# A change to a kernel

A Trainium2 kernel in raw Bass. Each change is traced through the code before it is run; then its result is given, and at the end why.

## The inputs

From the reference program:

~~~python
kernel_name = 'mk_macaron_d1_jaxref_r8_542a7a'
_drawn_inputs = setup_inputs
def setup_inputs(seed: int=0):
    np.random.seed(seed)
    _w = jnp.asarray
    def _L0_attn_setup():
        import jax, jax.numpy as jnp
        import numpy as np
        B, L, D, H = (4, 128, 128, 16)
        HD = D // H
        MAX_LEN = 128
        SCALE = HD ** 0.5
        def _rel_idx(seq_len):
            r = jnp.arange(seq_len)
            dist = r[None, :] - r[:, None]
            return jnp.clip(dist, -MAX_LEN, MAX_LEN) + MAX_LEN
        key = jax.random.key(seed)
        ks = jax.random.split(key, 7)
        sd = 1.0 / np.sqrt(D)
        x = jax.random.normal(ks[0], (B, L, D), dtype=jnp.float32)
        Wq = jax.random.normal(ks[1], (D, D), dtype=jnp.float32) * sd
        Wk = jax.random.normal(ks[2], (D, D), dtype=jnp.float32) * sd
        Wv = jax.random.normal(ks[3], (D, D), dtype=jnp.float32) * sd
        Wo = jax.random.normal(ks[4], (D, D), dtype=jnp.float32) * sd
        pek = jax.random.normal(ks[5], (2 * MAX_LEN + 1, HD), dtype=jnp.float32) / np.sqrt(HD)
        pev = jax.random.normal(ks[6], (2 * MAX_LEN + 1, HD), dtype=jnp.float32) / np.sqrt(HD)
        return {'x': x, 'Wq': Wq, 'Wk': Wk, 'Wv': Wv, 'Wo': Wo, 'pek': pek, 'pev': pev}
    _L0_attn_in = _L0_attn_setup()
    def _L0_ffn_setup():
        import jax, jax.numpy as jnp
        import numpy as np
        B, S, D = (4, 512, 128)
        DD = 4 * D
        N_EXPERTS = 8
        CAPACITY = 1.0
        LN_EPS = 1e-05
        key = jax.random.key(seed)
        ks = jax.random.split(key, 8)
        s1 = 1.0 / np.sqrt(D)
        s2 = 1.0 / np.sqrt(DD)
        return {'x': jax.random.normal(ks[0], (B, S, D), jnp.float32), 'gate_w': jax.random.normal(ks[1], (N_EXPERTS, D), jnp.float32) * 0.02, 'ln_w': jnp.ones((D,), jnp.float32), 'ln_b': jnp.zeros((D,), jnp.float32), 'fc1s': jax.random.normal(ks[2], (N_EXPERTS, DD, D), jnp.float32) * s1, 'b1s': jax.random.normal(ks[3], (N_EXPERTS, DD), jnp.float32) * s1, 'fc2s': jax.random.normal(ks[4], (N_EXPERTS, D, DD), jnp.float32) * s2, 'b2s': jax.random.normal(ks[5], (N_EXPERTS, D), jnp.float32) * s2}
    _L0_ffn_in = _L0_ffn_setup()
    _d = {'L0_attn_x': _L0_attn_in['x'], 'L0_attn_Wq': _L0_attn_in['Wq'], 'L0_attn_Wk': _L0_attn_in['Wk'], 'L0_attn_Wv': _L0_attn_in['Wv'], 'L0_attn_Wo': _L0_attn_in['Wo'], 'L0_attn_pek': _L0_attn_in['pek'], 'L0_attn_pev': _L0_attn_in['pev'], 'L0_ffn_gate_w': _L0_ffn_in['gate_w'], 'L0_ffn_ln_w': _L0_ffn_in['ln_w'], 'L0_ffn_ln_b': _L0_ffn_in['ln_b'], 'L0_ffn_fc1s': _L0_ffn_in['fc1s'], 'L0_ffn_b1s': _L0_ffn_in['b1s'], 'L0_ffn_fc2s': _L0_ffn_in['fc2s'], 'L0_ffn_b2s': _L0_ffn_in['b2s']}
    _x0 = _d['L0_attn_x']
    _d['L0_attn_x'] = jax.random.normal(jax.random.fold_in(jax.random.key(seed), 1), (16, 256, 128), dtype=_x0.dtype)
    del _x0
    return _d
def setup_inputs(seed=0):
    import zlib
    import numpy as np
    out = dict(_drawn_inputs(seed))
    spreads = {'L0_ffn_ln_w': (1.0, 0.6), 'L0_ffn_ln_b': (0.0, 0.8)}
    factors = {'L0_ffn_b1s': 8.0, 'L0_ffn_b2s': 8.0}
    for name, (base, spread) in spreads.items():
        noise = np.random.default_rng([zlib.crc32(name.encode()), seed]).standard_normal(out[name].shape)
        drawn = base * np.exp(spread * noise) if base else spread * noise
        out[name] = jnp.asarray(drawn.astype(out[name].dtype))
    for name, factor in factors.items():
        out[name] = (out[name] * factor).astype(out[name].dtype)
    return out
~~~

## The kernel

This version passes the check below. Parts that the changes do not touch are left out, as marked.

~~~python
from contextlib import ExitStack
import concourse.bass as bass
from concourse import mybir
F32 = mybir.dt.float32
BF16 = mybir.dt.bfloat16
I32 = mybir.dt.int32
U32 = mybir.dt.uint32
ALU = mybir.AluOpType
ACT = mybir.ActivationFunctionType
AX = mybir.AxisListType
P = 128
class Tally:
    def __init__(self, sem):
        self.sem, self.n, self.base = sem, 0, 0
    def inc(self, instruction, by=1):
# ... lines 16 to 18 left out
    def now(self):
        return self.n + self.base if not isinstance(self.base, int) or self.base else self.n
def macaron_block(nc, x, wq, wk, wv, wo, pek, pev, gate_w, ln_w, ln_b, fc1s, b1s, fc2s, b2s, out):
    NB, L, D = x.shape
    E, FF, _ = fc1s.shape
    TOK = NB * L
    NT = TOK // P
    CAP = TOK // E
    NJ = CAP // P
    NC = FF // P
    ET = E * NT
# ... lines 30 to 36 stand in the diff
        def sem(name):
            return ctx.enter_context(nc.semaphore(name))
        ARENA = 52000
        arena = ctx.enter_context(nc.sbuf_tensor("arena", [P, ARENA], F32))
        psum = ctx.enter_context(nc.psum_tensor("banks", [P, 8, 512], F32))
        taken = [0]
        H, HD = 16, D // 16
# ... lines 44 to 51 left out
        PW = 384
        assert L == 2 * P and H * HD == D and TERMS * 2 * HD <= 96
        def place(words, at=None):
            at = taken[0] if at is None else at
            taken[0] = max(taken[0], at + words)
            assert taken[0] <= ARENA, taken[0]
            return arena[:, at:at + words], at
        ident, _ = place(P)
# ... lines 60 to 66 stand in the diff
        gwT, _ = place(E)
        b1T, _ = place(E * NC)
        b2_all = place(E * D)[0].rearrange("p (e d) -> p e d", e=E)
        lnw, _ = place(1)
        lnb, _ = place(1)
        wT = place(4 * D)[0].rearrange("p (w d) -> p w d", w=4)
        rel_k = place(PW // 2)[0].bitcast(BF16)
        parity = place(1)[0]
        stats = place(NT * 6)[0].rearrange("p (t s) -> p t s", s=6)
        mv = place(NT * 2)[0].rearrange("p (t s) -> p t s", s=2)
        vare, s0, r0, rstd = (place(NT)[0] for _ in range(4))
        x_sb, _ = place(NT * D)
        x_sb = x_sb.rearrange("p (t d) -> p t d", d=D)
# ... lines 80 to 82 left out
        hT = place(2 * NC * CAP)[0].rearrange("p (b c s) -> p b c s", b=2, c=NC)
        xnT, _ = place(NT * D)
        raw1 = place(E * FF)[0].rearrange("p (e c d) -> p e c d", e=E, c=NC)
        raw2 = place(E * FF)[0].rearrange("p (e f) -> p e f", e=E)
        zt = place(NT * GW)[0].rearrange("p (t g) -> p t g", g=GW)
# ... lines 88 to 100 stand in the diff
        score_t = place(2 * P)[0]
        cand, flip, seen = (place(1)[0].bitcast(I32) for _ in range(3))
        bits = place(UNROLL + 1)[0].bitcast(I32)
        lane_cnt = place(1)[0].bitcast(BF16)
# ... lines 105 to 118 stand in the diff
        q_st, at_q = place(2 * H * PT // 2)
        q_st = q_st.bitcast(BF16).rearrange("p (r h n) -> p r h n", r=2, h=H)
        k_st, at_k = place(2 * H * PT // 2)
        k_st = k_st.bitcast(BF16).rearrange("p (r h n) -> p r h n", r=2, h=H)
        v_all = place(NT * H * 9)[0].rearrange("p (t h n) -> p t h n", t=NT, h=H)
        v_pair = place(2 * 4 * H * 9)[0].rearrange("p (r t h n) -> p r t h n", r=2, t=4, h=H)
        rel_v = place(2 * P * HD)[0]
# ... lines 126 to 134 left out
        lane_i, lane_f = place(1)[0].bitcast(I32), place(1)[0]
# ... lines 136 to 139 left out
        an = place(NT * D, at_probs)[0].rearrange("p (t d) -> p t d", d=D)
        anT = place(NT * D, at_probs + NT * D)[0]
        k_part = place(2 * 3 * 256, at_probs + 2 * NT * D)[0].bitcast(BF16).rearrange("p (r w n) -> p r w n", r=2, w=3)
        QP = 3 * 512
        q_part = place(2 * QP)[0].bitcast(BF16).rearrange("p (r n) -> p r n", r=2)
        rest = place(2 * 512, at_probs + 2 * NT * D + 3072)[0].rearrange("p (r n) -> p r n", r=2)
# ... lines 146 to 148 left out
        LANES = NT // 2
        def by_token(a):
            return a.rearrange("p (h e l) -> p l h e", h=2, e=E)
        table = [nc.dram_tensor(f"table{n}", [TOK, GW], F32).ap() for n in range(2)]
# ... lines 153 to 155 left out
        qs = nc.dram_tensor("query_parts", [2, 3, HD, H, TOK], BF16).ap()
        ks = nc.dram_tensor("key_parts", [3, HD, H, TOK], BF16).ap()
        pv_ext = nc.dram_tensor("rel_v_extended", [PW, HD], F32).ap()
# ... lines 159 to 165 left out
        s_const = sem("constants_ready")
        s_dve = Tally(sem("vector_steps"))
        s_pool = Tally(sem("pool_steps"))
        s_act = Tally(sem("scalar_steps"))
        s_sqrt_in, s_sqrt = sem("variance_ready"), sem("root_ready")
        s_tr = sem("transposed_bank")
# ... lines 172 to 189 stand in the diff
        s_h, s_g = sem("fc1_ready"), sem("gelu_ready")
        s_o, s_os = sem("fc2_ready"), sem("out_scaled")
        s_sc = sem("scattered")
# ... lines 193 to 218 left out
        s_rel = [sem(f"relative_outputs_loaded{c}") for c in range(4)]
        s_turned = sem("relative_outputs_in_token_order")
        s_nat = sem("outputs_normalised")
# ... lines 222 to 229 stand in the diff
        NYB = E
# ... lines 231 to 239 stand in the diff
                pair(2 * i + 1, 1, i)
                pair(2 * i + 2, 0, i + 1)
            pair(NP - 1, 1, NP // 2 - 1)
# ... lines 243 to 261 left out
        def stacked(pr, r):
            for a, b in RUNS:
                for c in range(2):
                    lanes = slice((TERMS * c + a) * HD, (TERMS * c + b) * HD)
                    q = qs[c, Q_PART[a], 0:HD, :, bass.ds(pr * PT, PT)]
                    q = q.unsqueeze(0).to_broadcast([b - a, HD, H, PT])
# ... lines 268 to 280 left out
        def load_relative(engine, c):
            u = QT // 16
            src = r_dram[:, :, c * u:c * u + u].rearrange("(c d) h n -> d h c n", d=HD)
            for d in range(HD):
                engine.dma_start(o_rel[c][d:P:HD, :].rearrange("h (c u) -> h c u", c=16), src[d]).then_inc(s_rel[c], 16)
# ... lines 286 to 290 left out
        def tr_bank(k):
            return psum[:, TR[k % 2], :]
# ... lines 293 to 300 left out
        def _(sp):
            xr = x.rearrange("b l d -> (b l) d").rearrange("(t p) d -> p t d", p=P)
            for c in range(4):
                sp.dma_start(x_sb[:, 8 * c:8 * c + 8, :], xr[:, 8 * c:8 * c + 8, :]).then_inc(s_x[c], 16)
            sp.dma_start(logit[0:E, 0:D], gate_w).then_inc(s_par, 16)
            sp.dma_start(logit[0:E * NC, D:2 * D], b1s.rearrange("e (c p) -> (e c) p", p=P)).then_inc(s_par, 16)
            sp.dma_start(lnw, ln_w.unsqueeze(1)).then_inc(s_par, 16)
            sp.dma_start(lnb, ln_b.unsqueeze(1)).then_inc(s_par, 16)
            for i, w in enumerate((wq, wk, wv, wo)):
                sp.dma_start(hT[:, 0, i, 0:D], w).then_inc(s_par, 16)
            sp.dma_start(hT[:, 1, 0, 0:2 * HD].rearrange("p (t d) -> p t d", t=2),
                         pek[0:2 * P, :].rearrange("(t p) d -> p t d", p=P)).then_inc(s_par, 16)
            sp.dma_start(b2_all, b2s.unsqueeze(0).to_broadcast([P, E, D])).then_inc(s_b2, 16)
            sp.dma_start(pv_ext[0:P - 1, :], pev[0:1, :].to_broadcast([P - 1, HD])).then_inc(s_pe1, 16)
            sp.dma_start(pv_ext[P - 1:3 * P - 1, :], pev[0:2 * P, :]).then_inc(s_pe1, 16)
            def expert_layer(n):
                if n:
                    sp.wait_ge(s_wor, NT // 4)
                for h in range(2):
# ... lines 320 to 333 stand in the diff
                for c in range(2):
                    r = (TERMS * c + t) * HD
                    src = step_part if c else ext_part[:, :, 1:PW]
                    sp.dma_start(rel_k[r:r + HD, 0:PW - 2], src[:, K_PART[t], 0:PW - 2]).then_inc(s_rk, 16)
            def attention():
                sp.wait_ge(s_ffn, 1)
                xm = x_mid.rearrange("(t p) d -> p t d", p=P)
                for c in range(4):
                    sp.dma_start(x_sb[:, 8 * c:8 * c + 8, :], xm[:, 8 * c:8 * c + 8, :]).then_inc(s_x[c], 16)
                sp.dma_start(inv_dram[0:1, 0:P], ones_row[0:1, :]).then_inc(s_rst, 16)
                sp.wait_ge(s_pe1, 32)
                sp.dma_start(rel_v, bass.AP(pv_ext.tensor, 0, [[HD, P], [1, 2 * P * HD]])).then_inc(s_rv, 16)
# ... lines 346 to 361 left out
                def store_heads(i, before, b, q):
                    reach(sp, s_chr, value_chunks(before, i))
                    for j in range(4):
                        dst = o_dram[j:H:4, 0:HD + 1, bass.ds(b * L + q * P, P)].rearrange("g d n -> d g n")
                        sp.dma_start(dst, o_sb[32 * j:32 * j + HD + 1, i % 2]).then_inc(s_ost[i % 2], 16)
# ... lines 367 to 400 left out
        def _(pool):
            def step(i):
                s_pool.inc(i)
                pool.wait_ge(s_pool.sem, s_pool.now())
            step(pool.memset(ident, 0.0))
            pool.affine_select(out=ident, in_=ident, compare_op=ALU.not_equal, fill=1.0, base=0,
                               pattern=[[-1, P]], channel_multiplier=1).then_inc(s_const, 1)
            step(pool.memset(same_bf, 1.0))
            blocks = same_bf.rearrange("p (e l) -> p e l", e=E)
            step(pool.affine_select(out=blocks, in_=blocks, compare_op=ALU.is_ge, fill=0.0, base=0,
                                    pattern=[[-LANES, E], [0, LANES]], channel_multiplier=1))
            pool.affine_select(out=blocks, in_=blocks, compare_op=ALU.is_ge, fill=0.0, base=LANES - 1,
                               pattern=[[LANES, E], [0, LANES]], channel_multiplier=-1).then_inc(s_const, 1)
            pool.wait_ge(s_const, 2)
            pool.affine_select(out=before_bf, in_=same_bf, compare_op=ALU.is_gt, fill=0.0, base=0,
                               pattern=[[1, P]], channel_multiplier=-1).then_inc(s_const, 1)
# ... lines 417 to 427 stand in the diff
                               channel_multiplier=1).then_inc(s_const, 1)
            pool.wait_ge(s_const, 8)
            step(pool.memset(rel_k, 0.0))
            pool.affine_select(out=rel_k[96:P, :], in_=rel_k[96:P, :], compare_op=ALU.is_ge, fill=-BIG,
                               base=2 * P - 2, pattern=[[-1, PW]], channel_multiplier=1).then_inc(s_const, 1)
# ... lines 433 to 448 stand in the diff
                            out=rows[:, s, :], out_offset=None, in_=table[n],
                            in_offset=bass.IndirectOffsetOnAxis(ap=idx[:, s:s + 1], axis=0)).then_inc(s_rows[e], 16)
                def scatter(e):
# ... lines 452 to 454 left out
                    for j in range(NJ):
                        s = e * NJ + j
                        pool.indirect_dma_start(
                            out=total[n], out_offset=bass.IndirectOffsetOnAxis(ap=idx[:, s:s + 1], axis=0),
                            in_=osb[:, e % 2, j, :], in_offset=None, compute_op=ALU.add).then_inc(s_sc, 16)
# ... lines 460 to 474 left out
            def settled(semaphore, value):
                reach(pool, semaphore, value)
                pool.wait_ge(s_const, 9)
            def attention():
# ... lines 479 to 481 left out
                pool.tensor_copy(eye2[64:P, :], ident[64:P, 64:P]).then_inc(s_eye, 1)
# ... lines 483 to 492 left out
                def pair(pr, r, k):
                    first, last = isinstance(pr, int) and pr == 0, isinstance(pr, int) and pr == NP - 1
                    if first:
                        pool.wait_ge(s_vr, NT // 4)
# ... lines 497 to 531 left out
        def _(act):
# ... lines 533 to 537 left out
            def parameters():
# ... lines 539 to 541 left out
                nc.scalar.copy(ext[:, P - 1:3 * P - 1], tr_bank(0)[0:HD, P:3 * P])
                nc.scalar.copy(ext[:, 0:P - 1], tr_bank(0)[0:HD, P:P + 1].to_broadcast([HD, P - 1]))
                nc.scalar.copy(ext[:, 3 * P - 1:3 * P], tr_bank(0)[0:HD, P:P + 1]).then_inc(s_trf, 1)
# ... lines 545 to 549 left out
            def expert_layer(n):
# ... lines 551 to 557 left out
                    nc.scalar.copy(xnT[:, 512 * k:512 * k + 512], tr_bank(tr + k)).then_inc(s_trf, 1)
                    if k in (1, 3):
                        root(QUARTERS[(k + 3) // 2])
# ... lines 561 to 572 stand in the diff
                        nc.scalar.copy(w1T[:, k // 2, :], tr_bank(tr + NXB + k)).then_inc(s_trf, 1)
                    else:
                        nc.scalar.copy(w2T[:, k // 2, :, :],
                                       tr_bank(tr + NXB + k).rearrange("p (c d) -> p c d", c=NC)).then_inc(s_trf, 1)
                for e in range(E):
                    for c in range(NC):
# ... lines 579 to 582 left out
                        nc.scalar.activation(hT[:, e % 2, c, :], psum[:, H_B[k % 2], :], ACT.Gelu_apprx_tanh,
                                             bias=b1T[:, e * NC + c:e * NC + c + 1]).then_inc(s_g, 1)
                    if n == 0:
                        if e == 0:
                            act.wait_ge(s_tr, tr + NAB)
                            act.wait_ge(s_tab, 16)
                            act.wait_ge(s_const, 9)
                        nc.scalar.copy(q_words[96:P, 4 * e:4 * e + 4],
                                       parity[96:P, :].unsqueeze(1).to_broadcast([32, 4, PT // 2])).then_inc(s_parity, 1)
            def attention():
                def first_part(i):
# ... lines 594 to 596 left out
                    nc.scalar.copy(part_of(i, 0), psum[:, 2 + i % 2, :]).then_inc(s_p1, 1)
# ... lines 598 to 625 left out
                def exp(s, pr):
# ... lines 627 to 641 left out
                    nc.scalar.activation(dst, psum[:, 2 * r:2 * r + 2, :].rearrange("p u (h n) -> p u h n", h=H),
                                         ACT.Exp, scale=HD ** -0.5).then_inc(s_prob, 1)
# ... lines 644 to 666 left out
                for c in range(4):
                    act.wait_ge(s_rel[c], 16 * HD)
# ... lines 669 to 677 left out
        def _(pe):
            pe.wait_ge(s_const, 9)
# ... lines 680 to 688 left out
            def expert_layer(n):
# ... lines 690 to 695 left out
                def gate(k):
                    pe.wait_ge(s_trf, 2 + n * (NAB + NXB) + k + 1)
                    for t in range(4 * k, 4 * k + 4):
                        last = pe.matmul(psum[:, B_GATE, E * t:E * t + E], xnT[:, P * t:P * t + P], gwT,
                                         start=True, stop=True)
                    return last
                for k in range(NXB):
                    pe.wait_ge(s_xn, n * NXB + k + 1)
                    bank = bank_of(k)
                    for c in range(4):
                        last = pe.transpose(bank[:, P * c:P * c + P], xn[:, 4 * k + c, :], ident)
# ... lines 707 to 711 left out
                for h in range(2):
                    last = pe.transpose(psum[:, B_GATE, P * h:P * h + P], score[:, P * h:P * h + P], ident)
                last.then_inc(s_scT, 1)
                with pe.Fori(0, SCORE_BITS // UNROLL) as i:
                    for u in range(UNROLL):
                        pe.wait_ge(s_mask, i * UNROLL + (n * SCORE_BITS + u + 1))
                        pe.matmul(psum[:, B_CNT, 0:1], same_bf, lane_cnt[:, 0:1], start=True, stop=True).then_inc(s_cnt, 1)
                pe.wait_ge(s_pre, 2 * n + 1)
                pe.matmul(psum[:, B_CNT, 0:1], same_bf, lane_tot[:, 0:1], start=True, stop=True)
# ... lines 721 to 730 stand in the diff
                    for c in range(NC):
# ... lines 732 to 746 stand in the diff
                    for j in range(NJ):
                        last = pe.transpose(bank[:, P * j:P * j + P], rows[:, e * NJ + j, 0:D], ident)
                    last.then_inc(s_tr, 1)
                def first_half(e):
                    pe.wait_ge(s_yT, n * E + e + 1)
                    for c in range(NC):
# ... lines 753 to 755 left out
                        pe.matmul(psum[:, H_B[k % 2], :], w1T[:, e, P * c:P * c + P], yT[:, e % 2, :],
                                  start=True, stop=True).then_inc(s_h, 1)
                def second_half(e):
# ... lines 759 to 761 left out
                    for j in range(NJ):
                        o = psum[:, O_B[e % 2], P * j:P * j + P]
                        for c in range(NC):
                            last = pe.matmul(o, hT[:, e % 2, c, P * j:P * j + P], w2T[:, e, c, :],
# ... lines 766 to 776 left out
            def attention():
# ... lines 778 to 805 left out
                pe.wait_ge(s_vr, NT // 4)
# ... lines 807 to 829 left out
                def turn_maxima(s, pr):
# ... lines 831 to 834 left out
                    pe.transpose(psum[0:32, T_BANK, 0:P], m_turn[:, s % 3, :], ident).then_inc(s_tT, 1)
                def subtract_maxima(s, pr):
                    pe.wait_ge(s_row, NS * pr + s + 1)
                    later = SLOTS[s][2]
                    for u in range(2):
                        for g in range(H // 2):
                            col = g if later else H // 2 * u + g
# ... lines 842 to 912 left out
        def _(dve):
            v = nc.vector
            def step(i):
                s_dve.inc(i)
                dve.wait_ge(s_dve.sem, s_dve.now())
# ... lines 918 to 923 left out
            def variances(tiles=range(NT)):
# ... lines 925 to 928 left out
                v.tensor_scalar(vare[:, a], mv[:, a, 1], EPS, None, ALU.add).then_inc(s_sqrt_in, 1)
            roots = [0]
            def inverse_deviations(tiles=range(NT)):
                a = slice(tiles[0], tiles[-1] + 1)
# ... lines 933 to 935 left out
                step(v.tensor_tensor(r0[:, a], r0[:, a], vare[:, a], ALU.mult))
                step(v.tensor_tensor(r0[:, a], r0[:, a], s0[:, a], ALU.add))
                step(v.tensor_scalar(r0[:, a], r0[:, a], 0.5, None, ALU.mult))
                step(v.reciprocal(rstd[:, a], r0[:, a]))
            def normalise(src, dst, done, tiles=range(NT)):
                inverse_deviations(tiles)
                for t in tiles:
                    i = v.tensor_scalar(dst[:, t, 0:D], src[:, t, :], mv[:, t, 0:1], rstd[:, t:t + 1],
                                        ALU.subtract, ALU.mult)
                    if t % 4 == 3:
                        i.then_inc(done, 1)
            def parts_of_pek():
# ... lines 948 to 952 left out
                n = PW - 1
                step(v.tensor_tensor(step_rest[:, 0:n], ext[:, 0:n], ext[:, 1:PW], ALU.subtract))
                step(v.tensor_copy(step_part[:, 0, 0:n], step_rest[:, 0:n]))
# ... lines 956 to 964 stand in the diff
                            step(row_statistics(x_sb, tiles, True))
                            variances(tiles)
                        if c:
# ... lines 968 to 973 stand in the diff
                lv = logit.rearrange("p (t e) -> p t e", e=E)
                step(v.tensor_reduce(lmax, lg, AX.X, ALU.max))
                v.tensor_tensor(lv, lg, lmax.unsqueeze(2).to_broadcast([P, NT, E]),
                                ALU.subtract).then_inc(s_centred, 1)
                step(row_statistics(xn, range(NT // 2, NT)))
                dve.wait_ge(s_exp, n + 1)
                step(v.tensor_reduce(lsum, lv, AX.X, ALU.add))
                step(v.reciprocal(lsum, lsum))
                v.tensor_tensor(by_token(score), lv.rearrange("p (l h) e -> p l h e", h=2),
                                lsum.rearrange("p (l h) -> p l h", h=2).unsqueeze(3).to_broadcast([P, LANES, 2, E]),
                                ALU.mult).then_inc(s_scored, 1)
                variances()
                step(v.memset(cand, 1 << (SCORE_BITS - 1)))
# ... lines 987 to 989 left out
                v.scalar_tensor_tensor(out=neg_mean, in0=mv[:, :, 0], scalar=-1.0, in1=rstd, op0=ALU.mult,
                                       op1=ALU.mult).then_inc(s_zin, 1)
                dve.wait_ge(s_scT, n + 1)
                step(v.tensor_copy(score_t, psum[:, B_GATE, 0:2 * P]))
                cand_f = cand.bitcast(F32)
                PER = 3 * UNROLL + 1
                start = s_dve.n
                with dve.Fori(0, SCORE_BITS // UNROLL) as i:
                    s_dve.base = i * PER
                    for u in range(UNROLL):
                        v.tensor_scalar(mask_bf, score_t, cand_f, None, ALU.is_ge, ALU.add,
                                        accum_out=lane_cnt[:, 0:1]).then_inc(s_mask, 1)
                        step(v.tensor_tensor(seen, cand, bits[:, u + 1:u + 2], ALU.bitwise_xor))
                        dve.wait_ge(s_cnt, i * UNROLL + (n * SCORE_BITS + u + 1))
                        step(v.scalar_tensor_tensor(out=flip, in0=psum[:, B_CNT, 0:1], scalar=float(CAP),
                                                    in1=bits[:, u:u + 1], op0=ALU.is_lt, op1=ALU.mult))
                        step(v.tensor_tensor(cand, seen, flip, ALU.bitwise_xor))
                    step(v.tensor_scalar(bits, bits, UNROLL, None, ALU.logical_shift_right))
                assert s_dve.n - start == PER
                s_dve.base = 0
                s_dve.n = start + PER * (SCORE_BITS // UNROLL)
                v.tensor_scalar(gt_bf, score_t, cand_f, None, ALU.is_gt, ALU.add, accum_out=lane_tot[:, 0:1])
                v.tensor_scalar(eq_bf, score_t, cand_f, None, ALU.is_equal, ALU.add,
                                accum_out=lane_tot[:, 1:2]).then_inc(s_pre, 1)
                dve.wait_ge(s_pre, 2 * n + 1)
                step(v.tensor_tensor_scan(scan, carry, eq_bf, 0.0, ALU.mult, ALU.add))
                dve.wait_ge(s_prer, 2 * n + 1)
                step(v.tensor_copy(carry_at, psum[:, B_CNT, 1:2]))
                step(v.tensor_tensor(need, psum[:, B_CNT, 0:1], carry_at, ALU.add))
                step(v.tensor_scalar(need, need, -1.0, float(CAP), ALU.mult, ALU.add))
                step(v.scalar_tensor_tensor(out=sel_bf, in0=scan, scalar=need, in1=eq_bf, op0=ALU.is_le, op1=ALU.mult))
                step(v.tensor_tensor(sel_bf, sel_bf, gt_bf, ALU.add))
# ... lines 1022 to 1054 stand in the diff
                        dve.wait_ge(s_sc, 64 * (n * E + e - 1))
                    if n == 0 and e == 0:
                        dve.wait_ge(s_b2, 16)
                    step(v.tensor_tensor(osb[:, e % 2], psum[:, O_B[e % 2], :].rearrange("p (j d) -> p j d", j=NJ),
                                         b2_all[:, e].unsqueeze(1).to_broadcast([P, NJ, D]), ALU.add))
                    for j in range(NJ):
                        last = v.tensor_scalar(osb[:, e % 2, j, :], osb[:, e % 2, j, :],
                                               rows[:, e * NJ + j, D + e:D + e + 1], 0.5, ALU.mult, ALU.mult)
                    last.then_inc(s_os, 1)
                def rows_in(e):
# ... lines 1065 to 1070 left out
                    v.tensor_scalar(yT[:, e % 2, :], tr_bank(tr + k), lnw, lnb, ALU.mult, ALU.add).then_inc(s_yT, 1)
                rows_in(0)
                for e in range(1, E + 1):
                    if e < E:
                        rows_in(e)
                    if e >= 2:
                        scale(e - 2)
                scale(E - 1)
            def attention():
                dve.wait_ge(s_const, 7)
                step(v.tensor_copy(lane_i, iota_p))
# ... lines 1082 to 1137 left out
                def reduce_relative(i, pr, bank=O_BANK):
# ... lines 1139 to 1143 left out
                    v.tensor_tensor(r_tmp.rearrange("p (n q) -> p n q", q=4),
                                    psum[:, bank, :].rearrange("p (n q) -> p n q", q=4),
                                    own_q.unsqueeze(1).to_broadcast([P, P, 4]), ALU.mult).then_inc(s_rrd, 1)
                    dve.wait_ge(s_rrd, relative_chunks(pr, i))
                    u = 8 * (i in REL_LATER) + 4 * (i % 2)
                    v.tensor_reduce(r_sb[:, :, :, u:u + 4].rearrange("p h b u -> p u b h"),
                                    r_tmp.rearrange("p (u b h q) -> p u b h q", u=4, b=2, h=H),
                                    AX.X, ALU.add).then_inc(s_rr, 1)
# ... lines 1152 to 1175 left out
                def normalised(c):
# ... lines 1177 to 1179 left out
                    v.tensor_tensor(o_nat[c], o_nat[c], o_inv[c], ALU.mult).then_inc(s_nat, 1)
                def residual(c):
                    for k in (2 * c, 2 * c + 1):
                        dve.wait_ge(s_wo, k + 1)
                        xk = x_sb[:, 4 * k:4 * k + 4, :]
                        v.tensor_tensor(xk, xk, psum[:, WO_BANK[k % 2], :].rearrange("p (t d) -> p t d", t=4),
                                        ALU.add).then_inc(s_wor, 1)
# ... lines 1187 to 1233 left out
~~~

## The check

Each version is built for the chip and then run in the instruction-level simulator with its race detector on. The run must end, and the outputs must be finite and agree with the reference within bounds. A version can fail by a data race, a semaphore race, a deadlock, NaN or inf, wrong values, a read of memory that it has not written, or a refusal by the build. The simulator fills memory that was never written with NaN and refuses most reads of bytes that still belong to an earlier tile.

## Change 1, to the kernel above

~~~diff
--- before.py
+++ after.py
@@ -30,7 +30,6 @@
     GW = D + E
     EPS = 1e-5
     SCORE_BITS, UNROLL = 30, 5
-    LO, HI = 32, CAP // 32
     assert D == P and NJ == 4 and NT == 32 and E == 8 and NC == 4
     ctx = ExitStack()
     with ctx:
@@ -60,7 +59,9 @@
         ones_bf = place(P // 2)[0].bitcast(BF16)
         same_bf = place(P // 2)[0].bitcast(BF16)
         before_bf = place(P // 2)[0].bitcast(BF16)
-        tile_bf = place(ET // 2)[0].bitcast(BF16)
+        slots = place(CAP // 2)[0].bitcast(BF16)
+        own = place(2)[0]
+        tile_no = place(2)[0].bitcast(BF16).rearrange("p (h o) -> p h o", h=2)
         iota_p = place(1)[0]
         carry, _ = place(ET)
         ones_row, _ = place(P)
@@ -88,13 +89,16 @@
         rows, at_xn = place(E * NJ * GW)
         rows = rows.rearrange("p (s g) -> p s g", g=GW)
         xn = place(NT * D, at_xn)[0].rearrange("p (t d) -> p t d", d=D)
-        half_xn = hT.rearrange("p b c s -> p (b c s)")
         yT, _ = place(2 * CAP)
         yT = yT.rearrange("p (b s) -> p b s", b=2)
         osb, _ = place(2 * CAP)
         osb = osb.rearrange("p (b j d) -> p b j d", b=2, j=NJ)
-        hot_lo = place(ET * LO // 2)[0].bitcast(BF16).rearrange("p (a n) -> p a n", a=LO)
-        hot_hi = half_xn.bitcast(BF16).rearrange("p (w b n) -> p w b n", w=2, b=HI)
+        count_bf = place(ET // 2 * 2)[0].bitcast(BF16).rearrange("p (o n) -> p o n", o=2)
+        reached = place(CAP)[0].bitcast(BF16).rearrange("p (h s) -> p h s", h=2)
+        holder = place(CAP)[0].bitcast(BF16).rearrange("p (h s) -> p h s", h=2)
+        passed = place(E * CAP // 2)[0].bitcast(BF16).rearrange("p (e s) -> p e s", e=E)
+        bounds = place(3)[0]
+        res_scale, res_bias = place(NT)[0], place(NT)[0]
         lmax, lsum = place(NT)[0], place(NT)[0]
         logit, _ = place(ET)
         score, _ = place(ET)
@@ -105,14 +109,10 @@
         lane_tot = place(1)[0].bitcast(BF16)
         need, carry_at = place(1)[0], place(1)[0]
         mask_bf, gt_bf, eq_bf, sel_bf = (place(P)[0].bitcast(BF16) for _ in range(4))
-        scan, place_t = (place(2 * P)[0] for _ in range(2))
-        pos_i, lo_i, hi_i = (place(ET)[0].bitcast(I32) for _ in range(3))
-        lo_bf, hi_bf = (place(ET // 2)[0].bitcast(BF16) for _ in range(2))
+        scan = place(2 * P)[0]
         neg_mean = place(NT)[0]
-        idx_p, _ = place(E * HI)
-        idx_i = place(E * HI)[0].bitcast(I32)
-        idx = place(E * NJ)[0].bitcast(U32)
-        eqhi = place(ET * HI // 2)[0].bitcast(BF16).rearrange("p (b n) -> p b n", b=HI)
+        idx_words = place(E * NJ)[0]
+        idx, idx_i = idx_words.bitcast(U32), idx_words.bitcast(I32)
         taken[0] = PHASE
         probs, at_probs = place(3 * 2 * H * P)
         probs = probs.rearrange("p (k n q) -> p k n q", k=3, n=2 * H)
@@ -172,18 +172,16 @@
         s_trf = sem("transposed_bank_read")
         s_xn = sem("xn_ready")
         s_z = sem("table_rows_ready")
-        s_half, s_init = sem("half_xn_ready"), sem("residual_ready")
+        s_res, s_init = sem("residual_factors_ready"), sem("residual_ready")
         s_zin = sem("row_statistics_ready")
         s_scored, s_scT = sem("scores_ready_by_expert"), sem("scores_transposed")
-        s_q, s_qT = sem("places_ready"), sem("places_transposed")
-        s_eqhi, s_hot_t = sem("high_places_ready"), sem("tile_numbers_placed")
+        s_hold, s_rank, s_pass = sem("slot_holders_ready"), sem("slot_counts_ready"), sem("passed_tokens_ready")
         s_logit = sem("logits_ready")
         s_centred = sem("logits_centred")
         s_exp = sem("exp_ready")
         s_mask, s_cnt = sem("mask_counted"), sem("counts_ready")
         s_pre, s_prer = sem("prefix_asked"), sem("prefix_ready")
-        s_hot, s_idx = sem("one_hots_ready"), sem("index_sums_ready")
-        s_idxi, s_idxd = sem("indices_ready"), sem("indices_spread")
+        s_idx, s_idxi = sem("index_sums_ready"), sem("indices_ready")
         s_tab, s_acc = sem("table_stored"), sem("residual_stored")
         s_rows = [sem(f"rows_gathered{e}") for e in range(E)]
         s_yT = sem("yT_ready")
@@ -222,8 +220,8 @@
         s_wo, s_wor = sem("output_projected"), sem("output_added")
         block = ctx.enter_context(nc.Block())
         TR = (0, 1)
-        B_GATE, B_CNT, B_IDX = 2, 3, 3
-        H_B, O_B = (4, 5), (6, 7)
+        B_GATE, B_CNT, B_IDX = 2, 3, 2
+        H_B, O_B, RANK_B = (4, 5), (6, 7), (4, 5, 6, 7)
         NWB = 2 * E
         NXB = NT // 4
         NAB = NWB + NXB
@@ -231,9 +229,9 @@
         TRN = NWB + NXB + NYB
         ext = osb.rearrange("p b j d -> p (b j d)")[0:HD, 0:PW]
         ext_rest = osb.rearrange("p b j d -> p (b j d)")[0:HD, PW:2 * PW]
-        step_rest = hot_lo.rearrange("p a n -> p (a n)").bitcast(F32)[0:HD, 0:PW]
+        step_rest = passed.rearrange("p e s -> p (e s)").bitcast(F32)[0:HD, 0:PW]
         ext_part = yT.rearrange("p b s -> p (b s)").bitcast(BF16)[0:HD, 0:3 * PW].rearrange("p (w n) -> p w n", w=3)
-        step_part = hot_lo.rearrange("p a n -> p (a n)")[0:HD, 2 * PW:5 * PW].rearrange("p (w n) -> p w n", w=3)
+        step_part = passed.rearrange("p e s -> p (e s)")[0:HD, 2 * PW:5 * PW].rearrange("p (w n) -> p w n", w=3)
         def in_pairs(engine, pair):
             pair(0, 0, 0)
             with engine.Fori(0, NP // 2 - 1) as i:
@@ -320,14 +318,10 @@
                     es = slice(4 * h, 4 * h + 4)
                     sp.dma_start(raw1[:, es], fc1s[es].rearrange("e (c p) d -> p e c d", p=P)).then_inc(s_raw, 16)
                     sp.dma_start(raw2[:, es], fc2s[es].rearrange("e d f -> d e f")).then_inc(s_raw, 16)
+                sp.wait_ge(s_z, 2 * n + 2)
+                sp.dma_start(table[n].rearrange("(t p) g -> p t g", p=P), zt).then_inc(s_tab, 16)
                 sp.wait_ge(s_init, n + 1)
                 sp.dma_start(total[n].rearrange("(t p) d -> p t d", p=P), x_sb).then_inc(s_acc, 16)
-                sp.wait_ge(s_z, 2 * n + 2)
-                sp.dma_start(table[n].rearrange("(t p) g -> p t g", p=P), zt).then_inc(s_tab, 16)
-                sp.wait_ge(s_idxi, n + 1)
-                for r in range(4):
-                    sp.dma_start(idx[32 * r:32 * r + 32, :],
-                                 idx_i[0:32, 32 * r:32 * r + 32].bitcast(U32)).then_inc(s_idxd, 16)
             sp.wait_ge(s_ext, 2)
             sp.wait_ge(s_const, 9)
             for t in range(TERMS):
@@ -417,11 +411,11 @@
             pool.memset(ones_bf, 1.0).then_inc(s_const, 1)
             pool.memset(ones_row, 1.0).then_inc(s_const, 1)
             step(pool.memset(carry, 1.0))
-            step(pool.iota(pos_i.rearrange("p (h e l) -> p h e l", h=2, e=E), pattern=[[1, 2], [0, E], [2, LANES]], base=0,
-                           channel_multiplier=0))
-            pool.tensor_copy(tile_bf, pos_i).then_inc(s_const, 1)
-            step(pool.iota(lo_i[:, 0:1], pattern=[[0, 1]], base=0, channel_multiplier=1))
-            pool.tensor_copy(iota_p, lo_i[:, 0:1]).then_inc(s_const, 1)
+            numbers = zt.rearrange("p t g -> p (t g)")[:, 0:CAP + 1].bitcast(I32)
+            step(pool.iota(numbers[:, 0:CAP], pattern=[[1, CAP]], base=-(CAP // 2), channel_multiplier=0))
+            pool.tensor_copy(slots, numbers[:, 0:CAP]).then_inc(s_const, 1)
+            step(pool.iota(numbers[:, CAP:CAP + 1], pattern=[[0, 1]], base=0, channel_multiplier=1))
+            pool.tensor_copy(iota_p, numbers[:, CAP:CAP + 1]).then_inc(s_const, 1)
             step(pool.memset(parity, 0.0))
             pool.affine_select(out=parity[96:P, :].bitcast(BF16), in_=parity[96:P, :].bitcast(BF16),
                                compare_op=ALU.not_equal, fill=1.0, base=0, pattern=[[-1, 2]],
@@ -433,16 +427,9 @@
             def expert_layer(n):
                 pool.wait_ge(s_scored, n + 1)
                 pool.tensor_copy(zt[:, :, D:GW].rearrange("p (l h) e -> p l h e", h=2), by_token(score)).then_inc(s_z, 1)
-                pool.wait_ge(s_half, n + 1)
-                pool.tensor_tensor(x_sb.rearrange("p t d -> p (t d)"), x_sb.rearrange("p t d -> p (t d)"),
-                                   half_xn, ALU.add).then_inc(s_init, 1)
-                pool.wait_ge(s_eqhi, n + 1)
-                pool.wait_ge(s_init, n + 1)
-                pool.tensor_tensor(hot_hi[:, 0], eqhi, tile_bf.unsqueeze(1).to_broadcast([P, HI, ET]),
-                                   ALU.mult).then_inc(s_hot_t, 1)
-                pool.wait_ge(s_idxd, 64 * (n + 1))
                 pool.wait_ge(s_tab, 16 * (n + 1))
                 def gather(e):
+                    pool.wait_ge(s_idxi, n * E + e + 1)
                     for j in range(NJ):
                         s = e * NJ + j
                         pool.indirect_dma_start(
@@ -561,12 +548,16 @@
                 act.wait_ge(s_centred, n + 1)
                 nc.scalar.activation(logit, logit, ACT.Exp).then_inc(s_exp, 1)
                 root(ALL)
-                nc.scalar.activation(half_xn, xn.rearrange("p t d -> p (t d)"), ACT.Copy, scale=0.5).then_inc(s_half, 1)
                 act.wait_ge(s_zin, n + 1)
                 for t in range(NT):
                     last = nc.scalar.activation(zt[:, t, 0:D], xn[:, t, :], ACT.Identity,
                                                 bias=neg_mean[:, t:t + 1], scale=rstd[:, t:t + 1])
                 last.then_inc(s_z, 1)
+                act.wait_ge(s_res, n + 1)
+                for t in range(NT):
+                    last = nc.scalar.activation(x_sb[:, t, :], x_sb[:, t, :], ACT.Identity,
+                                                bias=res_bias[:, t:t + 1], scale=res_scale[:, t:t + 1])
+                last.then_inc(s_init, 1)
                 for k in range(NWB):
                     act.wait_ge(s_tr, tr + NXB + k + 1)
                     if k % 2 == 0:
@@ -721,10 +712,30 @@
                 pe.matmul(psum[:, B_CNT, 1:2], before_bf, lane_tot[:, 1:2], start=True, stop=True).then_inc(s_prer, 1)
                 pe.wait_ge(s_pre, 2 * n + 2)
                 pe.matmul(psum[:, B_CNT, 2:3], before_bf, lane_tot[:, 0:1], start=True, stop=True).then_inc(s_prer, 1)
-                pe.wait_ge(s_q, n + 1)
-                for h in range(2):
-                    last = pe.transpose(psum[:, B_GATE, P * h:P * h + P], place_t[:, P * h:P * h + P], ident)
-                last.then_inc(s_qT, 1)
+                def passed_of(e):
+                    pair_of = slice(32 * (e // 2), 32 * (e // 2) + 32)
+                    if e >= len(RANK_B):
+                        pe.wait_ge(s_pass, n * E + e - len(RANK_B) + 1)
+                    for h in range(2):
+                        last = pe.matmul(psum[:, RANK_B[e % len(RANK_B)], :], count_bf[pair_of, e % 2, P * h:P * h + P],
+                                         holder[pair_of, h, :], start=(h == 0), stop=(h == 1))
+                    last.then_inc(s_rank, 1)
+                def index_of(e):
+                    pair_of = slice(32 * (e // 2), 32 * (e // 2) + 32)
+                    pe.wait_ge(s_pass, n * E + e + 1)
+                    for j in range(NJ):
+                        o = psum[:, B_IDX, NJ * e + j:NJ * e + j + 1]
+                        pe.matmul(o, passed[:, e, P * j:P * j + P], ones_bf[:, 0:1], start=True, stop=False)
+                        for h in range(2):
+                            last = pe.matmul(o, holder[pair_of, h, P * j:P * j + P], tile_no[pair_of, h, e % 2:e % 2 + 1],
+                                             start=False, stop=(h == 1))
+                    last.then_inc(s_idx, 1)
+                pe.wait_ge(s_hold, n + 1)
+                passed_of(0)
+                for e in range(E):
+                    if e + 1 < E:
+                        passed_of(e + 1)
+                    index_of(e)
                 pe.wait_ge(s_raw, 64 * (n + 1))
                 for k in range(NWB):
                     bank, e = bank_of(NXB + k), k // 2
@@ -732,15 +743,6 @@
                         src = raw2[:, e, P * c:P * c + P] if k % 2 else raw1[:, e, c, :]
                         last = pe.transpose(bank[:, P * c:P * c + P], src, ident)
                     last.then_inc(s_tr, 1)
-                pe.wait_ge(s_hot, n + 1)
-                pe.wait_ge(s_hot_t, n + 1)
-                for e in range(E):
-                    for t in range(NT):
-                        col = (t % 2) * P + e * LANES + t // 2
-                        last = pe.matmul(psum[0:LO, B_IDX, 2 * HI * e:2 * HI * e + 2 * HI],
-                                         hot_lo[:, :, col], hot_hi[:, :, :, col],
-                                         start=(t == 0), stop=(t == NT - 1))
-                last.then_inc(s_idx, 1)
                 def turn_rows(e):
                     pe.wait_ge(s_rows[e], 64 * (n + 1))
                     bank = bank_of(NWB + NXB + e)
@@ -956,9 +958,23 @@
                 step(v.tensor_tensor(step_rest[:, 0:n], step_rest[:, 0:n], step_part[:, 0, 0:n], ALU.subtract))
                 step(v.tensor_copy(step_part[:, 1, 0:n], step_rest[:, 0:n]))
                 v.tensor_tensor(step_part[:, 2, 0:n], step_rest[:, 0:n], step_part[:, 1, 0:n], ALU.subtract).then_inc(s_ext, 1)
+            def slot_constants():
+                dve.wait_ge(s_const, 7)
+                step(v.tensor_copy(cand, iota_p))
+                v.tensor_scalar(flip, cand, 4, 1, ALU.logical_shift_right, ALU.bitwise_and)
+                step(v.tensor_scalar(seen, cand, LANES - 1, 8, ALU.bitwise_and, ALU.logical_shift_left))
+                v.tensor_copy(carry_at, seen)
+                step(v.tensor_copy(own[:, 1:2], flip))
+                step(v.tensor_scalar(own[:, 0:1], own[:, 1:2], -1.0, 1.0, ALU.mult, ALU.add))
+                for h in range(2):
+                    for o in range(2):
+                        last = v.tensor_scalar(tile_no[:, h, o:o + 1], carry_at, float(P * h), own[:, o:o + 1],
+                                               ALU.add, ALU.mult)
+                step(last)
             def expert_layer(n):
                 tr = 2 + n * TRN + (NXB if n else 0)
                 if not n:
+                    slot_constants()
                     for c in range(5):
                         if c < 4:
                             tiles = range(8 * c, 8 * c + 8)
@@ -968,6 +984,9 @@
                             normalise(x_sb, xn, s_xn, range(8 * c - 8, 8 * c))
                     parts_of_pek()
                 dve.wait_ge(s_xn, (n + 1) * NXB)
+                v.tensor_scalar(res_scale, rstd, 0.5, 1.0, ALU.mult, ALU.add)
+                v.scalar_tensor_tensor(out=res_bias, in0=mv[:, :, 0], scalar=-0.5, in1=rstd, op0=ALU.mult,
+                                       op1=ALU.mult).then_inc(s_res, 1)
                 row_statistics(xn, range(NT // 2))
                 dve.wait_ge(s_logit, n + 1)
                 lg = psum[:, B_GATE, 0:ET].rearrange("p (t e) -> p t e", e=E)
@@ -1022,33 +1041,32 @@
                 step(v.tensor_tensor_scan(scan, carry, sel_bf, 0.0, ALU.mult, ALU.add))
                 v.tensor_copy(lane_tot[:, 0:1], scan[:, 2 * P - 1:2 * P]).then_inc(s_pre, 1)
                 dve.wait_ge(s_prer, 2 * n + 2)
-                step(v.tensor_copy(carry_at, psum[:, B_CNT, 2:3]))
-                v.scalar_tensor_tensor(out=place_t, in0=scan, scalar=carry_at, in1=sel_bf, op0=ALU.add,
-                                       op1=ALU.mult).then_inc(s_q, 1)
-                dve.wait_ge(s_qT, n + 1)
-                step(v.tensor_scalar(pos_i, psum[:, B_GATE, 0:ET], -1.0, None, ALU.add))
-                v.tensor_scalar(lo_i, pos_i, LO - 1, None, ALU.bitwise_and)
-                step(v.tensor_scalar(hi_i, pos_i, 5, None, ALU.arith_shift_right))
-                v.tensor_copy(lo_bf, lo_i)
-                step(v.tensor_copy(hi_bf, hi_i))
-                for b in range(HI):
-                    last = v.tensor_scalar(eqhi[:, b, :], hi_bf, float(b), None, ALU.is_equal)
-                last.then_inc(s_eqhi, 1)
+                step(v.tensor_scalar(bounds[:, 0:1], psum[:, B_CNT, 2:3], -(CAP / 2), None, ALU.add))
+                ends = scan.rearrange("p (h n) -> p h n", h=2)[:, :, P - 1]
+                step(v.tensor_scalar(bounds[:, 1:3], ends, bounds[:, 0:1], None, ALU.add))
+                for o in range(2):
+                    v.tensor_scalar(count_bf[:, o, :], scan, bounds[:, 0:1], own[:, o:o + 1], ALU.add, ALU.mult)
+                for h in range(2):
+                    last = v.tensor_scalar(reached[:, h, :], slots, bounds[:, h:h + 1], None, ALU.is_ge)
+                step(last)
+                for h in range(2):
+                    last = v.scalar_tensor_tensor(out=holder[:, h, :], in0=slots, scalar=bounds[:, h + 1:h + 2],
+                                                  in1=reached[:, h, :], op0=ALU.is_lt, op1=ALU.mult)
+                last.then_inc(s_hold, 1)
+                def passed_of(e):
+                    dve.wait_ge(s_rank, n * E + e + 1)
+                    v.tensor_tensor(passed[:, e, :], psum[:, RANK_B[e % len(RANK_B)], :], slots,
+                                    ALU.is_le).then_inc(s_pass, 1)
+                def index_of(e):
+                    dve.wait_ge(s_idx, n * E + e + 1)
+                    v.tensor_copy(idx_i[:, NJ * e:NJ * e + NJ], psum[:, B_IDX, NJ * e:NJ * e + NJ]).then_inc(s_idxi, 1)
                 if not n:
                     dve.wait_ge(s_rk, 16 * 2 * TERMS)
-                for a in range(LO):
-                    v.tensor_scalar(hot_lo[:, a, :], lo_bf, float(a), None, ALU.is_equal)
-                dve.wait_ge(s_eqhi, n + 1)
-                dve.wait_ge(s_init, n + 1)
-                v.tensor_scalar(hot_hi[:, 1], eqhi, iota_p, None, ALU.mult).then_inc(s_hot, 1)
-                dve.wait_ge(s_idx, n + 1)
-                si = psum[0:LO, B_IDX, 0:2 * HI * E].rearrange("p (e w b) -> p e w b", e=E, w=2)
-                ip = idx_p[0:LO, :].rearrange("p (e b) -> p e b", e=E)
-                step(v.tensor_copy(ip, si[:, :, 1, :]))
-                step(v.scalar_tensor_tensor(out=ip, in0=si[:, :, 0, :], scalar=float(P), in1=ip,
-                                            op0=ALU.mult, op1=ALU.add))
-                v.tensor_copy(idx_i[0:LO, :].rearrange("p (r e j) -> p r e j", r=4, e=E),
-                              idx_p[0:LO, :].rearrange("p (e j r) -> p r e j", e=E, j=NJ)).then_inc(s_idxi, 1)
+                passed_of(0)
+                for e in range(E):
+                    if e + 1 < E:
+                        passed_of(e + 1)
+                    index_of(e)
                 def scale(e):
                     dve.wait_ge(s_o, n * E + e + 1)
                     if e >= 2:
~~~

### Trace

1. Hunks in order.
- `LO, HI` removed.
- `tile_bf` replaced by `slots` (512 bf16), `own`, `tile_no` [P,2,2].
- `half_xn`, `hot_lo`, `hot_hi` removed; new `count_bf` [P,2,256], `reached`, `holder` [P,2,512], `passed` [P,8,512], `bounds`, `res_scale`, `res_bias`.
- `idx`, `idx_i` become two views of `idx_words`.
- Semaphores `s_res`, `s_hold`, `s_rank`, `s_pass` added; `s_half`, `s_q`, `s_qT`, `s_eqhi`, `s_hot_t`, `s_hot`, `s_idxd` removed.
- `B_IDX` moves from 3 to 2 (equal to `B_GATE`); `RANK_B = (4, 5, 6, 7)`.
- `step_rest`, `step_part` now alias `passed`.
- SP stores the table before the residual; index-spreading DMAs go.
- Pool builds `slots`, `iota_p` through scratch in `zt`; the residual add goes; `gather(e)` waits on `s_idxi`.
- ScalarE rescales `x_sb` in place.
- PE gains `passed_of`, `index_of`; the one-hot matmuls go.
- VectorE gains `slot_constants`, the residual factors, `bounds`, `holder`, `passed_of`, `index_of`.

2. Bank 2 as index bank. PE `index_of(e)` writes `psum[:, B_IDX, NJ * e + j]` after `pe.wait_ge(s_pass, n * E + e + 1)` and raises `s_idx`. VectorE `index_of(e)` waits on `s_idx` and reads columns `4e..4e+3` of that bank. For n = 0 the VectorE order is `passed_of(0)`, `passed_of(1)`, `index_of(0)`, `passed_of(2)`, `index_of(1)`, and so on.
- e = 0: PE writes columns 0..3 at `s_pass >= 1`. Earlier reads of bank 2 (`lg`, the copy into `score_t`) are stepped or behind stepped work before `s_hold`; ordered.
- e = 1: PE writes columns 4..7 at `s_pass >= 2`. That increment comes from VectorE `passed_of(1)`, which precedes VectorE `index_of(0)`, the read of columns 0..3. PE's other wait, in `passed_of(2)`, applies only for `e >= 4`.
- e = 4: PE `passed_of(5)` waits `s_pass >= 2`; `index_of(4)` waits `s_pass >= 5`, raised just before VectorE `index_of(3)` reads columns 12..15.
- e = 7: PE writes 28..31 at `s_pass >= 8`, raised before the read of 24..27.

Does anything keep the PE write of expert e+1 away from the read of expert e? PE never waits on `s_idxi`. Both accesses cover all 128 partitions, so all four quadrants. The Trainium skill, "PSUM — Partial Sum Buffer", states that a TensorE write and a VectorE read in one bank and quadrant collide even at disjoint columns, and asks for a guard by bank, not by address. Seven unordered pairs per layer follow, the first at e = 0 against e = 1. The removed code had one `s_idx` increment after all matmuls and then read. This is a bank conflict.

3. Accumulation in bank 2. Each column runs `start=True`, then two adds, before the next column starts; matmuls complete in program order per the Trainium skill, "TensorE: Matmul & The Clock Gate". A later `start=True` clears bits only, so finished columns keep their data.

4. Rank banks. PE `passed_of(e)` writes bank 4 + e % 4; VectorE reads it after `s_rank >= e + 1`. Reuse: e = 4 rewrites bank 4 after `s_pass >= 1`; e = 7 rewrites bank 7 after `s_pass >= 4`. Both match the reader. The fc1 and fc2 matmuls come after PE's `s_pass >= 8`. For n = 1 the last attention use of banks 4 to 7 is in lines left out.

5. PE operands. `pair_of` gives start partitions 0, 32, 64, 96 for both operands, K = 32, output 512 fp32, one bank: within the tile positions that the tensor page cited in step 3 lists. `index_of` puts a K = 128 matmul and two K = 32 matmuls into one column; the K = 128 one spans the rows of the K = 32 tile. Experts e and e+1 change row tile at odd e, with a K = 128 matmul between them in bank 2, and different rank banks. Whether the builder or detector objects to this mix the Trainium skill does not say; it stays a smaller risk.

6. Values. Lane p holds expert p // 16, lane l = p % 16, column h·128 + q, token 256·l + 128·h + q. `seen = (p & 15) << 8` gives 256·l; `tile_no` adds 128·h, masked by `own`, where `flip = (p >> 4) & 1` is the expert's parity. 128·t with t ≤ 31 is exact in bf16. `slots` runs −256..255 and counts −256..256, exact in bf16. `holder[h]` is 1 where `bounds[h] <= slot < bounds[h+1]`, one (lane, h) per slot of an expert. The other expert of the pair is zeroed in `count_bf` and `tile_no`. `passed` counts positions whose inclusive count is ≤ slot, which is q. Slot 0 held by lane 3, h = 1, q = 5 gives 768 + 128 + 5 = 901. Residual: x·(1 + 0.5·rstd) − 0.5·mean·rstd equals x + 0.5·xn. The arithmetic holds.

7. Residual factors. `rstd` is written under `step`, `mv` before it; `s_xn >= (n+1)·NXB` orders the reads of `x_sb` by `normalise`. The read of `mv` is followed by `variances()`, which rewrites `mv` on the same engine; part of its body is left out. `res_scale` has no increment, and `s_res` rides on the next instruction of the same in-order queue. ScalarE waits `s_res`, then raises `s_init` for SP. Ordered.

8. `slot_constants`. `s_const` counts: ident 1, same 2, before 3, ones 4 and 5, slots 6, `iota_p` 7; `wait_ge(s_const, 7)` fits the constant used in `attention`. `cand` is stepped before its reads; the step on `seen` covers `flip`; `carry_at` is covered by the step on `own[:, 1:2]`. `count_bf` reads stepped `bounds`, `reached` is stepped before `holder`, and `count_bf` precedes `s_hold`.

9. Scratch in `zt`. Pool reads `numbers` up to `s_const` 7. ScalarE writes `zt` after `s_zin`, raised by VectorE after its wait for 7. Pool's own `zt` copy waits `s_scored`. Closed by that chain.

10. Alias of `passed`. `step_part` ends at bf16 column 1920 of 4096. VectorE waits `s_rk >= 16 * 2 * TERMS` before `passed_of(0)`, so the loads into `rel_k` have landed.

11. Removed waits. `gather(e)` now waits `s_idxi >= n·8 + e + 1` for its four columns. `hT` no longer aliases `half_xn`, so dropping `s_init` on VectorE costs nothing visible. `rows` aliases `xn`: gathers follow `s_tab`, which follows ScalarE's `zt` writes that read `xn`. The wait of scatter on `s_acc` is left out. SP's reordered waits form no cycle: `s_z` precedes `s_init` on ScalarE. Space shrinks by about 4000 words in this phase.

12. Weighing. Values, counts and aliases close. The one fault followed to its end is step 2: from e = 1 of the first expert layer PE writes bank 2 while VectorE may read the previous expert's columns, with no ordering on any schedule. The bytes are disjoint, so a pass needs a detector that ignores banks. The mixed tiles of step 5 rank second. The forecast is a data race by PSUM bank conflict.

Verdict before the run: it fails with a data race (chance of passing: 30 in 100).

### Result

The version failed with a data race.

~~~text
PsumBankConflict: PSUM bank conflict (core 0): DVE READ(banks) and the earlier PE WRITE(banks) both use PSUM bank 2, partitions 0-31, and nothing orders them: the earlier instruction is PE instruction #135 and engine DVE is only synchronized with PE instructions through #123.
Prior Instruction I-2202 :  PE Matmult out=[dt.float32@banks_set+1031:[[4096, 128], [1, 1]]] in=[dt.bfloat16@arena_set+256:[[104000, 128], [1, 1]], dt.bfloat16@arena_set+88544:[[104000, 128], [1, 128]]] start_tensor_calc=True stop_tensor_calc=False tile_size=(128, 128) tile_position=(0, 0) 
Current Instruction I-8834 : DVE TensorCopy wait:S[index_sums_ready]>=1 out=[dt.int32@arena_set+47584:[[52000, 128], [1, 4]]] in=[dt.float32@banks_set+1024:[[4096, 128], [1, 4]]]  update:S[indices_ready]++1
~~~

## Trying a fix

Step 2 found this at e = 0 against e = 1: PE #135 writes offset 1031, bank 2 column 7, while DVE reads columns 0..3 knowing PE only through #123. PE's `index_of` needs the previous expert's `s_idxi`; waiting there keeps the banks and the rank look-ahead.

~~~diff
--- before.py
+++ after.py
@@ -724,4 +724,5 @@
                     pair_of = slice(32 * (e // 2), 32 * (e // 2) + 32)
                     pe.wait_ge(s_pass, n * E + e + 1)
+                    pe.wait_ge(s_idxi, n * E + e)
                     for j in range(NJ):
                         o = psum[:, B_IDX, NJ * e + j:NJ * e + j + 1]
~~~

Each write of bank 2 now follows the completed copy of the previous expert's columns, in both layers; the first wait, for 0, is free. No cycle forms: the copy for expert e - 1 needs `s_rank` up to e + 1 and `s_idx` up to e, both raised earlier by PE. The remaining risk is a fault hidden so far, chiefly the row tiles from e = 2 on or left-out waits in the second layer; these weigh less than the closed ordering. Chance of passing: 77 in 100.

The patched version passed the check.

The run confirms that with this wait the check reports nothing more, the later experts and second layer included; the patched version was not run on a chip. The patch cures the fault and keeps the per-expert pipeline. It gives up the overlap of PE's index matmuls for one expert with VectorE's read of the previous one. Index sums in two alternating banks could keep that.

## Why change 1 failed

The rule comes from the Trainium skill, "PSUM — Partial Sum Buffer": two engines must be kept apart per bank and quadrant, even at disjoint columns. The kernel before the change raised `s_idx` once a layer, after all index matmuls, so its read had the bank alone.

A chip would be harmed when the accesses overlap (not run): that page reports error status 1004 and wrong read data, here gather indices.

The trace in hindsight. Step 2 decided it, naming the reported pair before the run.

The result settles step 12's doubt: for these two engines in PSUM the detector works by bank, not by bytes. The second risk, step 5's mix of K = 128 and K = 32 matmuls in one column, stands unchanged in the patched version, so the build and simulator accept it; on a chip it is not run. Steps 4 (attention's last use of banks 4 to 7), 7 (`variances` rewriting `mv`) and 11 (the scatter's wait on `s_acc`) rested on left-out lines, and the repair alters none of them.

To carry over. When one matmul-then-read phase becomes a per-item pipeline that packs items into different columns of one PSUM bank, check that the PE write of item e + 1 is ordered against the VectorE read of item e wherever both touch the same bank and quadrant. Any wait by PE on an increment that is ordered after the read will do; if the two are to overlap, they need different banks or quadrants.
